# Cross-attention with layer norm, then a top-2 routed expert feed-forward layer

A Trainium2 kernel in raw Bass, and a series of changes to it. Each change is traced through the code, then its result is given.

The kernel runs 16 batches through a software pipeline: each step handles up to six batches at once, from measuring and projecting through attention and renormalising to routing and publishing. Meanwhile the tensor, scalar and vector engines turn the expert weights and split them into fp16 high and low parts in `w1hi`, `w1lo`, `w2hi` and `w2lo`; the tails of the last two first serve as scratch for setup data. Pool scatters token and row numbers into `slot_table`, which the sync engine first fills with padding entries. In the second phase 39 blocks load their entries, gather tokens, run both expert matmuls and scatter-add the results into `z_rows`, and a last layer norm produces the output. Everything is ordered by hand-written semaphore waits between the engines and the DMAs.

## The inputs

The reference program's inputs, by name, type and shape:

~~~text
x: float32 [16, 256, 256]
ctx_1024: float32 [16, 120, 256]
L0_xattn_Wq: float32 [256, 256]
L0_xattn_bq: float32 [256]
L0_xattn_Wk: float32 [256, 256]
L0_xattn_bk: float32 [256]
L0_xattn_Wv: float32 [256, 256]
L0_xattn_bv: float32 [256]
L0_ffn_Wr: float32 [8, 256]
L0_ffn_br: float32 [8]
L0_ffn_W1: float32 [8, 1024, 256]
L0_ffn_b1: float32 [8, 1024]
L0_ffn_W2: float32 [8, 256, 1024]
L0_ffn_b2: float32 [8, 256]
L0_ffn_ln_w: float32 [256]
L0_ffn_ln_b: float32 [256]
~~~

## The kernel

This version passes the check below. Parts that the changes do not touch are left out, as marked.

~~~python
from contextlib import ExitStack
import concourse.bass as bass
from concourse import mybir
F32 = mybir.dt.float32
F16 = mybir.dt.float16
BF16 = mybir.dt.bfloat16
I32 = mybir.dt.int32
U32 = mybir.dt.uint32
ALU = mybir.AluOpType
ACT = mybir.ActivationFunctionType
AX = mybir.AxisListType
P = 128
EPS_LN = 1e-5
EPS_FFN = 1e-12
W_SCALE = 64.0
def at_least(eng, sem, n):
    if not (isinstance(n, int) and n <= 0):
        eng.wait_ge(sem, n)
def alone(eng, sem, n, tally):
    if not (isinstance(n, int) and n <= 0):
        eng.wait_ge(sem, n)
        eng.sem_inc(tally, 1)
def build(nc, x, ctx_in, Wq, bq, Wk, bk, Wv, bv, Wr, br, W1, b1, W2, b2, ln_w, ln_b, out):
    NB, SQ, D = x.shape
    SK = ctx_in.shape[1]
    E, FF, _ = W1.shape
    KD = D // P
    KF = FF // P
    TJ = SQ // P
    NT = NB * TJ
    TOK = NB * SQ
    TOPK = 2
    TB = 2
    BT = TB * P
    FULL = TOPK * TOK // BT
    SHORT = E - 1
    BLOCKS = FULL + SHORT
    HALF = FULL // 2
    PER_EXPERT = TOK // P
    UNITS = E * PER_EXPERT + E * TB
    QUAD = 2
    SCALE = float(D) ** -0.5
    assert KD == 2 and TJ == 2 and NB == 2 * E and FULL % 4 == 0 and SHORT % 2 == 1 and SK <= P
    FIELDS = 3
    slot_table = nc.dram_tensor("slot_table", (UNITS * P, FIELDS), I32).ap()
    tokens_dram = nc.dram_tensor("tokens_dram", (TOK, D), F32).ap()
    z_rows = nc.dram_tensor("z_rows", (TOK + UNITS * P, D), F32).ap()
    x_v = x.rearrange("b (j p) d -> p b j d", p=P)
    out_v = out.rearrange("b (j p) d -> p b j d", p=P)
    ctx_v = ctx_in.rearrange("b s d -> s b d")
    w1_v = W1.rearrange("e (c p) d -> p e c d", p=P)
    w2_v = W2.rearrange("e (k p) f -> p e k f", p=P)
    tok_v = tokens_dram.rearrange("(b j p) d -> p b j d", p=P, j=TJ)
    z_v = z_rows[0:TOK, :].rearrange("(b j p) d -> p b j d", p=P, j=TJ)
    table_v = slot_table.rearrange("(t q) c -> t (q c)", q=P)
    with ExitStack() as stack:
        def sb(name, shape, dt=F32):
            return stack.enter_context(nc.sbuf_tensor(name, shape, dt))
        def sem(name):
            return stack.enter_context(nc.semaphore(name))
        def sem2(name):
            return [sem(f"{name}{i}") for i in range(2)]
        WE = KF * D
        w1hi = sb("w1hi", [P, E * WE], F16)
        w1lo = sb("w1lo", [P, E * WE], F16)
        w2hi = sb("w2hi", [P, E * WE], F16)
        w2lo = sb("w2lo", [P, E * WE], F16)
        x1 = sb("x1", [P, NB, TJ, D])
        ident = sb("ident", [P, P])
# ... lines 70 to 74 left out
        minus_half = sb("minus_half", [P, 2, TJ])
        ids = sb("ids", [P, NT * TOPK, 2], I32)
        mt = sb("mt", [P, KD, D])
        wv_ext = sb("wv_ext", [P, KD, D + 1])
# ... lines 79 to 84 left out
        stage = [sb(f"stage{i}", [P, KF * D]) for i in range(2)]
        late_lo = w2lo[:, (E - 2) * WE:].bitcast(F32)
        late_hi = w2hi[:, (E - 2) * WE:].bitcast(F32)
        wqkv = late_lo[:, 0:3 * KD * D].rearrange("p (w k d) -> p w k d", w=3, k=KD)
        wr_in = late_hi[0:E, 0:D]
        b1_in = late_hi[0:E * KF, D:D + P]
        bqk = sb("bqk", [P, 2, KD])
        bq_rep = late_hi[:, 512:512 + KD * P].rearrange("p (k q) -> p k q", k=KD)
        c_col = sb("c_col", [P, 1])
        PADS = -(-UNITS // P)
        pad_home = [late_hi[:, 1024:], late_hi[:, 1024 + FIELDS * P:], late_lo[:, 3 * KD * D:]]
        pad_rows = [pad_home[i][:, 0:FIELDS * P].bitcast(I32).rearrange("p (q c) -> p q c", c=FIELDS) for i in range(PADS)]
        ctx_sb = [sb(f"ctx_sb{i}", [P, D]) for i in range(2)]
        st = [sb(f"st{i}", [P, 2, TJ, 6]) for i in range(2)]
        mv = [sb(f"mv{i}", [P, 2, TJ, 2]) for i in range(2)]
        ve = [sb(f"ve{i}", [P, 2, TJ]) for i in range(2)]
        nmu = [sb(f"nmu{i}", [P, 2, TJ]) for i in range(2)]
        rn = [sb(f"rn{i}", [P, 2, 2, TJ]) for i in range(2)]
        xn = [sb(f"xn{i}", [P, TJ, D]) for i in range(2)]
        xn2 = [sb(f"xn2_{i}", [P, TJ, D]) for i in range(2)]
        xnt = sb("xnt", [P, KD, SQ])
        work = sb("work", [P, KD * SQ + 2 * KD * SK + 2 * D + 2 * SK + TJ * SK + TJ * P + 64])
        cut = [0]
        def piece(rows, cols):
            cut[0] += cols
            return work[0:rows, cut[0] - cols:cut[0]]
# ... lines 111 to 123 left out
        ix = sb("ix", [P, TJ, E], U32)
        ixf = sb("ixf", [P, TJ, TOPK])
        oh = sb("oh", [P, TJ, TOPK, E])
        chosen = sb("chosen", [P, TJ, E], BF16)
        seen = sb("seen", [P, E], BF16)
        slot_e = sb("slot_e", [P, TJ, E])
        prod = sb("prod", [P, TJ, TOPK, E])
        slotf = sb("slotf", [P, TJ * TOPK])
        slots = [sb(f"slots{i}", [P, TJ * TOPK], I32) for i in range(2)]
        rows_now = [sb(f"rows_now{i}", [P, TJ * TOPK, FIELDS], I32) for i in range(2)]
        leads = [rows_now[i][:, :, 2].bitcast(F32).rearrange("p (j k) -> p j k", k=TOPK) for i in range(2)]
        jota = sb("jota", [P, BLOCKS])
        passed = work[:, 0:BLOCKS * (E - 1)].rearrange("p (t e) -> p t e", e=E - 1)
        skipped = work[:, 1024:1024 + BLOCKS * (E - 1)].rearrange("p (t e) -> p t e", e=E - 1)
        cnt, units_i, odd_i = (work[:, 320 + E * i:320 + E * (i + 1)].bitcast(I32) for i in range(3))
        units, odd, even, ends, taken, rest, rest_ends, hops = (work[:, 400 + E * i:400 + E * (i + 1)] for i in range(8))
        spare = work[:, 480:481]
        eidf = work[:, 600:600 + BLOCKS]
        firstf = work[:, 700:700 + BLOCKS]
        rowf = work[:, 800:800 + BLOCKS]
        eid = sb("eid", [P, BLOCKS], I32)
        woff = sb("woff", [1, BLOCKS], I32)
        row = sb("row", [1, BLOCKS], I32)
        idx_f = work[:, E * D:E * D + FIELDS * TB * BLOCKS].rearrange("p (t j c) -> p t j c", j=TB, c=FIELDS)
        idx_all = work[:, E * D:E * D + FIELDS * TB * BLOCKS].bitcast(I32).rearrange("p (t j c) -> p t j c", j=TB, c=FIELDS)
        half_tanh = [sb(f"half_tanh{i}", [P, TB]) for i in range(2)]
        gates = [sb(f"gates{i}", [P, TB]) for i in range(2)]
        gidx = [sb(f"gidx{i}", [P, TB], I32) for i in range(2)]
        sidx = [sb(f"sidx{i}", [P, TB], I32) for i in range(2)]
        b1s = [sb(f"b1s{i}", [P, KF]) for i in range(2)]
        b2_bc = work[:, 0:E * D]
        lnw_bc, lnb_bc = ctx_sb[0], ctx_sb[1]
        xg, y_sb = xn, xn2
        xparts = xnt[:, :, :].rearrange("p k q -> p (k q)").bitcast(F16).rearrange("p (i k q) -> p i k q", i=2, k=KD)
        xhi, xlo = xparts[:, 0, :, :], xparts[:, 1, :, :]
# ... lines 159 to 161 left out
        def by_batch(t):
            return t[:, :].bitcast(F32).rearrange("p (b j d) -> p b j d", b=NB, j=TJ)
        z_all = by_batch(w1hi)
        zw_all = by_batch(w1lo)
        o_all = by_batch(w2hi)
        small = w2lo[:, :].bitcast(F32)
# ... lines 168 to 172 left out
        bank = [stack.enter_context(nc.psum_tensor(f"bank{i}", [P, 512], F32)) for i in range(8)]
        b_x = bank[0][:, :].rearrange("p (k q) -> p k q", k=KD)
        b_ctxt = bank[1][:, 0:KD * SK].rearrange("p (k s) -> p k s", k=KD)
        b_kt = bank[1][:, 256:256 + KD * SK].rearrange("p (k s) -> p k s", k=KD)
# ... lines 177 to 186 left out
        HB = len(f_h)
        def tiles(m):
            return 1 if isinstance(m, int) and m >= HALF else TB
        def landed(m):
            return 16 * (TB * HALF + m - HALF) if isinstance(m, int) and m > HALF else 16 * TB * m
# ... lines 192 to 277 left out
        N_SMALL = 6
        PEEL = 8
        GROUPS = 3
        LATE = 4
        SLOTS = (1, 3)
        ROUTED = 64
        def group_of(t, project, i):
            if project is not None and i < GROUPS:
                m, p = project
                return GROUPS * (2 * m + p) + i, (i + p) % 2, p, p, m, i, i == 0
            if not isinstance(t, int) or t <= NB:
                return None
            if t > NB + 4:
                r = t - NB - 3
            elif i in SLOTS:
                r, i = divmod(2 * (t - NB - 1) + SLOTS.index(i), 4)
            else:
                return None
            return GROUPS * NB + 4 * r + i, i % 2, r % 2, r // 2, 4 * (r % 2) + i, GROUPS, i == 0
        def late_groups(do, first, end):
            for n in range(first, end):
                do(NB + 5 + n // 4, None, n % 4)
        def steps(eng, step, last):
            def one(m, u):
                back = []
                for d in range(6):
                    t = 2 * m + u
                    inside = not isinstance(t, int) or 0 <= t - d < NB
                    back.append((m - (d + 1 - u) // 2, (u + d) % 2) if inside else None)
                step(2 * m + u, u, *back)
            for t in range(PEEL):
                one(t // 2, t % 2)
            with eng.Fori(PEEL // 2, NB // 2) as m:
                one(m, 0)
                one(m, 1)
            for t in range(NB, NB + last):
                one(t // 2, t % 2)
        @block.sync
        def _(sp):
            def load_rows_in(m, p):
                b = 2 * m + p
                at_least(sp, x_loaded[p], 16 * m)
                sp.dma_start(x1[:, bass.ds(b, 1), :, :].rearrange("p a j d -> p (a j) d"), x_v[:, bass.ds(b, 1), :, :].rearrange("p a j d -> p (a j) d")).then_inc(x_loaded[p], 16)
                at_least(sp, ctxt_mm, b - 1)
                sp.dma_start(ctx_sb[p][0:SK, :], ctx_v[:, bass.ds(b, 1), :].rearrange("p a d -> p (a d)")).then_inc(ctx_loaded[p], 16)
            def load_weights(m, p):
                b = 2 * m + p
                at_least(sp, w_mm, GROUPS * (b - 1))
                if p:
                    dst = stage[1][:, :].rearrange("p (k f) -> p k f", k=KD)[:, :, 0:GROUPS * 2 * P]
                    src = w2_v[:, bass.ds(m, 1), :, 0:GROUPS * 2 * P]
                else:
                    dst = stage[0][:, 0:GROUPS * 2 * D].rearrange("p (c d) -> p c d", d=D)
                    src = w1_v[:, bass.ds(m, 1), 0:GROUPS * 2, :]
                sp.dma_start(dst, src.rearrange("p a c d -> p (a c) d")).then_inc(w_loaded[p], 16)
            def load_late(r):
                sp.wait_ge(w_mm, GROUPS * (NB - 1) if r == 0 else GROUPS * NB + 4 * (r - 1))
                e = slice(4 * (r % 2), 4 * (r % 2) + 4)
                if r < 2:
                    dst = stage[r % 2][:, :].rearrange("p (e c d) -> p e c d", e=4, d=D)
                    src = w1_v[:, e, GROUPS * 2:, :]
                else:
                    dst = stage[r % 2][:, :].rearrange("p (e k f) -> p e k f", e=4, k=KD)
                    src = w2_v[:, e, :, GROUPS * 2 * P:]
                for a in range(4):
                    ins = sp.dma_start(dst[:, a], src[:, a]).then_inc(w_loaded[r % 2], 16)
# ... lines 344 to 346 left out
                sp.dma_start(bqk[:, 0, :], bq.rearrange("(k p) -> p k", p=P)).then_inc(small_loaded, 16)
                sp.dma_start(bqk[:, 1, :], bk.rearrange("(k p) -> p k", p=P)).then_inc(small_loaded, 16)
            sp.dma_start(wr_in, Wr).then_inc(small_loaded, 16)
            sp.dma_start(b1_in, b1.rearrange("e (c p) -> (e c) p", p=P)).then_inc(small_loaded, 16)
            sp.dma_start(bv_bc[:, :], bv.partition_broadcast(P)).then_inc(small_loaded, 16)
            sp.dma_start(br_bc[:, :], br.partition_broadcast(P)).then_inc(small_loaded, 16)
            load_rows_in(0, 0)
            load_weights(0, 0)
            load_rows_in(0, 1)
            sp.wait_ge(consts_pool, 1)
            for i in range(PADS):
                n = min(P, UNITS - i * P)
                sp.dma_start(table_v[i * P:i * P + n, :], pad_rows[i][0:n].rearrange("p q c -> p (q c)")).then_inc(table_blank, 16)
            load_weights(0, 1)
            def step(t, u, measure, project, attend, renorm, route, publish):
                ahead = measure is not None and not (isinstance(t, int) and t < 2)
                if ahead:
                    load_rows_in(*measure)
                if isinstance(t, int) and t in (NB, NB + 1, NB + 3):
                    load_late((NB, NB + 1, NB + 3).index(t))
                if route is not None:
                    mr, pr = route
                    r = 2 * mr + pr
                    sp.wait_ge(xn2_ready, r + 1)
                    sp.dma_start(tok_v[:, bass.ds(r, 1), :, :].rearrange("p a j d -> p (a j) d"), xn2[pr][:, :, :]).then_inc(xn2_stored[pr], 16)
                    sp.dma_start(z_v[:, bass.ds(r, 1), :, :].rearrange("p a j d -> p (a j) d"), xn2[pr][:, :, :]).then_inc(xn2_stored[pr], 16)
                if ahead:
                    load_weights(*measure)
            steps(sp, step, 4)
            load_late(3)
            sp.wait_ge(ctxt_mm, NB)
            sp.dma_start(lnb_bc[:, :], ln_b.partition_broadcast(P)).then_inc(shift_loaded, 16)
            for p in range(2):
                sp.wait_ge(published[p], ROUTED * NB // 2)
            sp.wait_ge(blocks_ready, 1)
            def load_rows(m, p):
                j = 2 * m + p
                at_least(sp, idx_loaded[p], 16 * m)
                tb = tiles(m)
                r = sp.value_load(row[0:1, bass.ds(j, 1)], min_val=0, max_val=UNITS - tb)
                sp.dma_start(idx_all[:, bass.ds(j, 1), 0:tb, :].rearrange("p a j c -> p (a j c)"),
                             slot_table[bass.ds(r * P, tb * P), :].rearrange("(p j) c -> p (j c)", j=tb)).then_inc(idx_loaded[p], 16)
            for p in range(2):
                load_rows(0, p)
            for p in range(2):
                load_rows(1, p)
            for p in range(2):
                sp.wait_ge(gathered[p], 16 * TB)
            sp.dma_start(b2_bc, b2.rearrange("e d -> (e d)").partition_broadcast(P)).then_inc(late_loaded, 16)
            sp.dma_start(lnw_bc[:, :], ln_w.partition_broadcast(P)).then_inc(late_loaded, 16)
            with sp.Fori(2, HALF) as m:
# ... lines 398 to 407 left out
                             z_v[:, s, :, :].rearrange("p b j d -> p (b j) d")).then_inc(z_loaded[q], 16)
            for q in range(NB // QUAD):
                s = slice(QUAD * q, QUAD * (q + 1))
                sp.wait_ge(o_ready, QUAD * (q + 1))
                sp.dma_start(out_v[:, s, :, :].rearrange("p b j d -> p (b j) d"),
                             o_all[:, s, :, :].rearrange("p b j d -> p (b j) d")).then_inc(stored, 16)
            sp.wait_ge(stored, 16 * (NB // QUAD))
        @block.gpsimd
        def _(pool):
            for i in range(PADS):
                nc.gpsimd.iota(pad_rows[i][:, :, 0], [[1, P]], base=0, channel_multiplier=0)
                nc.gpsimd.iota(pad_rows[i][:, :, 2], [[0, P]], base=0, channel_multiplier=0)
                ins = nc.gpsimd.iota(pad_rows[i][:, :, 1], [[1, P]], base=TOK + i * P * P, channel_multiplier=P)
            ins.then_inc(consts_pool, 1)
            nc.gpsimd.memset(ident[:, :], 0.0)
            nc.gpsimd.memset(before[:, :], 1.0)
            nc.gpsimd.memset(ones[:, :], 1.0)
            nc.gpsimd.memset(ones_bf[:, :], 1.0)
            nc.gpsimd.memset(seen[:, :], 0.0)
            nc.gpsimd.memset(minus_half[:, :, :], -0.5).then_inc(pool_self, 1)
            pool.wait_ge(pool_self, 1)
            nc.gpsimd.affine_select(out=ident[:, :], in_=ident[:, :], compare_op=ALU.not_equal, fill=1.0, base=0,
                                    pattern=[[-1, P]], channel_multiplier=1)
            nc.gpsimd.affine_select(out=before[:, :], in_=before[:, :], compare_op=ALU.is_gt, fill=0.0, base=0,
                                    pattern=[[1, P]], channel_multiplier=-1)
            nc.gpsimd.iota(iota8[:, :], [[1, E]], base=0, channel_multiplier=0, allow_small_or_imprecise_dtypes=True)
            nc.gpsimd.iota(slot0[:, :], [[TOK, E]], base=0, channel_multiplier=0, allow_small_or_imprecise_dtypes=True)
            nc.gpsimd.iota(jota[:, 0:FULL], [[TB, FULL]], base=0, channel_multiplier=0, allow_small_or_imprecise_dtypes=True)
            nc.gpsimd.iota(jota[:, FULL:], [[1, SHORT]], base=0, channel_multiplier=0, allow_small_or_imprecise_dtypes=True)
            nc.gpsimd.iota(ids[:, :, 0], [[P, NT], [0, TOPK]], base=0, channel_multiplier=1)
            nc.gpsimd.iota(ids[:, :, 1], [[P, NT], [0, TOPK]], base=0, channel_multiplier=1).then_inc(consts_pool, 1)
            tick = [1]
            def then_self(ins):
                tick[0] += 1
                ins.then_inc(pool_self, 1)
                pool.wait_ge(pool_self, tick[0])
            def norm(count, mean, var, nmu, ve, half, scale, shift, eps, ready):
                nc.gpsimd.tensor_scalar(nmu, mean, -1.0, None, ALU.mult)
                nc.gpsimd.tensor_scalar(ve, var, eps, None, ALU.add).then_inc(norm_self, 1)
                pool.wait_ge(norm_self, 2 * count + 1)
                nc.gpsimd.tensor_tensor(scale, ve, half, ALU.pow).then_inc(norm_self, 1)
                pool.wait_ge(norm_self, 2 * count + 2)
                nc.gpsimd.tensor_tensor(shift, nmu, scale, ALU.mult).then_inc(ready, 1)
            def step(t, u, measure, project, attend, renorm, route, publish):
                if measure is not None or renorm is not None:
                    w = slice(0 if measure is not None else 1, 2 if renorm is not None else 1)
                    at_least(pool, xn_ready, min(t - 1, NB) if isinstance(t, int) else t - 1)
                    at_least(pool, xn2_ready, t - 4)
                    alone(pool, stats_ready, t + 1, tally_pool)
                    norm(t, mv[u][:, w, :, 0], mv[u][:, w, :, 1], nmu[u][:, w, :], ve[u][:, w, :], minus_half[:, w, :],
                         rn[u][:, w, 0, :], rn[u][:, w, 1, :], EPS_LN, rn_ready)
                if publish is not None:
                    m, p = publish
                    b = 2 * m + p
                    n = TJ * TOPK
                    if isinstance(b, int) and b == 0:
                        pool.wait_ge(table_blank, 16 * PADS)
                    at_least(pool, published[p], ROUTED * m)
                    nc.gpsimd.tensor_copy(rows_now[p][:, :, 0:2], ids[:, bass.ds(b * n, n), :]).then_inc(rows_copied, 1)
                    pool.wait_ge(rows_copied, b + 1)
                    alone(pool, leads_ready, b + 1, tally_pool)
                    alone(pool, slots_ready, b + 1, tally_pool)
                    for a in range(n):
                        nc.gpsimd.indirect_dma_start(
                            out=slot_table, out_offset=bass.IndirectOffsetOnAxis(ap=slots[p][:, a:a + 1], axis=0),
                            in_=rows_now[p][:, a, :], in_offset=None).then_inc(published[p], 16)
            steps(pool, step, 5)
            def fetch(m, p):
                j = 2 * m + p
                e = pool.value_load(eid[0:1, bass.ds(j, 1)], min_val=0, max_val=E - 1)
                pool.wait_ge(idx_loaded[p], 16 * (m + 1))
                at_least(pool, gathered[p], landed(m))
                tb = tiles(m)
                nc.gpsimd.tensor_copy(gidx[p][:, 0:tb], idx_all[:, bass.ds(j, 1), 0:tb, 0].rearrange("p a j -> p (a j)")).then_inc(gidx_ready, 1)
                pool.wait_ge(gidx_ready, j + 1)
                alone(pool, xg_mm, j - 1, tally_pool)
                for t in range(tb):
                    nc.gpsimd.indirect_dma_start(
                        out=xg[p][:, t, :], out_offset=None, in_=tokens_dram,
                        in_offset=bass.IndirectOffsetOnAxis(ap=gidx[p][:, t:t + 1], axis=0)).then_inc(gathered[p], 16)
                at_least(pool, gelu_ready, HB * (j - 1))
                nc.gpsimd.tensor_copy(b1s[p][:, :], b1t[:, bass.ds(e * KF, KF)]).then_inc(b1_staged, 1)
            def give(m, p):
                j = 2 * m + p
                at_least(pool, scattered[p], landed(m))
                tb = tiles(m)
                nc.gpsimd.tensor_copy(sidx[p][:, 0:tb], idx_all[:, bass.ds(j, 1), 0:tb, 1].rearrange("p a j -> p (a j)")).then_inc(sidx_ready, 1)
                pool.wait_ge(sidx_ready, j + 1)
                if isinstance(m, int):
                    at_least(pool, scattered[1 - p], landed(m + p))
                else:
                    pool.wait_ge(scattered[1 - p], 16 * TB * (m + p))
                alone(pool, y_ready, j + 1, tally_pool)
                for t in range(tb):
                    nc.gpsimd.indirect_dma_start(
                        out=z_rows, out_offset=bass.IndirectOffsetOnAxis(ap=sidx[p][:, t:t + 1], axis=0),
                        in_=y_sb[p][:, t, :], in_offset=None, compute_op=ALU.add).then_inc(scattered[p], 16)
            pool.wait_ge(blocks_ready, 1)
# ... lines 506 to 531 left out
            def root(q):
                s = slice(QUAD * q, QUAD * (q + 1))
                pool.wait_ge(ve3_ready, q + 1)
                nc.gpsimd.tensor_tensor(rs3[:, s, :], ve3[:, s, :], half3, ALU.pow).then_inc(rs3_ready, 1)
            def add_rows(b):
                pool.wait_ge(zw_ready, b + 1)
                nc.gpsimd.tensor_tensor(o_all[:, b, :, :], zw_all[:, b, :, :], x1[:, b, :, :], ALU.add).then_inc(o_ready, 1)
            root(0)
            root(1)
            for q in range(2, NB // QUAD):
                for b in range(QUAD * (q - 2), QUAD * (q - 1)):
                    add_rows(b)
                root(q)
            for b in range(NB - 2 * QUAD, NB):
                add_rows(b)
        @block.tensor
        def _(pe):
            pe.wait_ge(consts_pool, 2)
            pe.wait_ge(proj_w_loaded, 48)
            wq, wk, wv = (wqkv[:, i, :, :] for i in range(3))
            for c in range(KD):
                for k in range(KD):
                    ins = nc.tensor.matmul(bank[c][:, 0:D], wk[:, k, c * P:(c + 1) * P], wq[:, k, :],
                                           start=(k == 0), stop=(k == KD - 1))
            ins.then_inc(setup_mm, 1)
            for k in range(KD):
                for c in range(KD):
# ... lines 559 to 578 left out
            def transpose_group(t, project, i):
                if group_of(t, project, i) is None:
                    return
                n, w, p, second_w, e, g, starts = group_of(t, project, i)
                if starts:
                    pe.wait_ge(w_loaded[p], 16 * (e + 1) if project is not None else 16 * (E + 4 * (second_w + 1)))
                at_least(pe, wlo_ready, n - 1)
                for q in range(4):
                    c, k = q // 2, q % 2
                    if project is not None:
                        c += 2 * g
                        col = k * FF + c * P if second_w else c * D + k * P
                    else:
                        col = (e % 4) * 4 * P + (k * 2 * P + c * P if second_w else c * D + k * P)
                    ins = nc.tensor.transpose(b_w[w][:, q * P:(q + 1) * P], stage[p][:, col:col + P], ident[:, :])
                ins.then_inc(w_mm, 1)
            def turned(out, src, count):
                for k in range(KD):
                    for j in range(TJ):
                        ins = nc.tensor.transpose(out[:, k, j * P:(j + 1) * P], src[:, j, k * P:(k + 1) * P], ident[:, :])
                ins.then_inc(count, 1)
            def step(t, u, measure, project, attend, renorm, route, publish):
# ... lines 601 to 622 left out
                if route is not None:
                    mr, pr = route
                    r = 2 * mr + pr
                    pe.wait_ge(xn2_ready, r + 1)
                    pe.wait_ge(xnt_ready, min(t - 1, NB) if isinstance(t, int) else t - 1)
                    turned(b_x, xn2[pr], x2t_mm)
                if project is not None:
                    pe.wait_ge(ctxt_ready, b + 1)
# ... lines 631 to 645 left out
                if project is not None:
                    pe.wait_ge(xn_ready, b + 1)
                    at_least(pe, xn2t_ready, b - 2)
                    turned(b_x, xn[p], xt_mm)
                if project is not None:
                    for c in range(KD):
                        for k in range(KD):
                            ins = nc.tensor.matmul(b_kt[:, c, :], mt[:, k, c * P:(c + 1) * P], ctxt[:, k, :],
                                                   start=(k == 0), stop=(k == KD - 1))
                    ins.then_inc(k_mm, 1)
                if attend is not None:
                    pe.wait_ge(exp_ready, a + 1)
                    for j in range(TJ):
                        ins = nc.tensor.transpose(b_pt[:, j, :], probs[:, j, :], ident[:, :])
                    ins.then_inc(pt_mm, 1)
                transpose_group(t, project, 1)
                if route is not None:
                    pe.wait_ge(xn2t_ready, r + 1)
                    at_least(pe, slot_self, 5 * r - 4)
                    for j in range(TJ):
                        for k in range(KD):
                            ins = nc.tensor.matmul(b_lg[:, j, :], xn2t[:, k, j * P:(j + 1) * P], wrt[:, k, :],
                                                   start=(k == 0), stop=(k == KD - 1))
                    ins.then_inc(lg_mm, 1)
                if attend is not None:
                    pe.wait_ge(pt_ready, a + 1)
                    at_least(pe, x1_ready, a)
                    for j in range(TJ):
                        ins = nc.tensor.matmul(b_o[:, j, :], pt[:, j, :], v_sb[pa], start=True, stop=True)
                    ins.then_inc(o_mm, 1)
                transpose_group(t, project, 2)
                transpose_group(t, project, 3)
            steps(pe, step, 5)
            pe.wait_ge(seen_ready, NB)
            pe.wait_ge(slots_ready, NB)
            nc.tensor.matmul(bank[5][:, 0:E], ones_bf[:, :], seen[:, :], start=True, stop=True).then_inc(count_mm, 1)
            late_groups(transpose_group, 0, 8)
            pe.wait_ge(blocks_ready, 1)
            def turn(m, p):
                j = 2 * m + p
                pe.wait_ge(gathered[p], landed(m + 1))
                at_least(pe, xlo_ready, j)
                for k in range(KD):
                    for t in range(tiles(m)):
                        ins = nc.tensor.transpose(f_x[:, k, t * P:(t + 1) * P], xg[p][:, t, k * P:(k + 1) * P], ident[:, :])
                ins.then_inc(xg_mm, 1)
            def weights_at(m, p):
                return pe.value_load(woff[0:1, bass.ds(2 * m + p, 1)], min_val=0, max_val=(E - 1) * WE)
            def up(m, p, at, after):
                j = 2 * m + p
                bt = tiles(m) * P
                pe.wait_ge(xlo_ready, j + 1)
                for c in range(KF):
# ... lines 699 to 704 left out
                    for k in range(KD):
                        col = bass.ds(at + (c * D + k * P), P)
                        nc.tensor.matmul(dst, w1hi[:, col], xhi[:, k, 0:bt], start=(k == 0), stop=False)
                        nc.tensor.matmul(dst, w1hi[:, col], xlo[:, k, 0:bt], start=False, stop=False)
                        ins = nc.tensor.matmul(dst, w1lo[:, col], xhi[:, k, 0:bt], start=False, stop=(k == KD - 1))
                    if c % 2 == 1:
                        ins.then_inc(h_mm, 1)
                return later
            def down(m, p, at, after=None, turned=None):
                j = 2 * m + p
                later = None
                at_least(pe, y_ready, j)
                for c in range(KF):
                    if c == KF // 2 and turned is not None:
                        turn(*turned)
                    if c % 2 == 0:
                        pe.wait_ge(split_ready, HB * j + c // 2 + 1)
                    if c == KF - 3 and after is not None:
                        later = weights_at(*after)
                    col = bass.ds(at + c * D, D)
                    for t in range(tiles(m)):
                        h = slice((c * tiles(m) + t) * P, (c * tiles(m) + t + 1) * P)
# ... lines 727 to 732 left out
            def pair(m):
                at = up(m, 1, weights_at(m, 1), (m, 0))
                at = down(m, 0, at, (m + 1, 0), turned=(m + 1, 0))
                at = up(m + 1, 0, at, (m, 1))
                down(m, 1, at, turned=(m + 1, 1))
            LAST = BLOCKS // 2 - 1
            turn(0, 0)
# ... lines 740 to 747 left out
            at = up(LAST, 1, weights_at(LAST, 1), (LAST, 0))
            at = down(LAST, 0, at, (LAST + 1, 0), turned=(LAST + 1, 0))
            at = up(LAST + 1, 0, at, (LAST, 1))
            down(LAST, 1, at)
            down(LAST + 1, 0, weights_at(LAST + 1, 0))
        @block.scalar
        def _(act):
# ... lines 755 to 760 left out
            nc.scalar.copy(wrt[:, :, :], bank[4][:, 0:KD * E].rearrange("p (k e) -> p k e", k=KD))
            nc.scalar.copy(b1t[:, :], bank[4][:, 64:64 + E * KF]).then_inc(setup_ev, 1)
            act.wait_ge(setup_mm, 5)
            nc.scalar.copy(wv_ext[:, :, D], bank[5][:, 0:2])
            nc.scalar.copy(g_col[:, :], bank[5][:, 2:4])
            nc.scalar.copy(c_col[:, :], bank[5][:, 4:5]).then_inc(setup_ev, 1)
            act.wait_ge(setup_ev, 3)
            nc.scalar.activation(ident_c[:, :], ident[:, :], ACT.Identity, scale=c_col[:, 0:1]).then_inc(setup_ev, 2)
            act.wait_ge(setup_ev, 5)
            act.wait_ge(table_blank, 16 * PADS)
            def high_part(t, project, i):
                if group_of(t, project, i) is None:
                    return
                n, w, p, second_w, e, g, starts = group_of(t, project, i)
                act.wait_ge(w_mm, n + 1)
                dst = w2hi if second_w else w1hi
                nc.scalar.activation(dst[:, bass.ds(e * WE + g * 512, 512)], b_w[w], ACT.Copy,
                                     scale=W_SCALE).then_inc(whi_ready, 1)
            def normalised(out, batch, u, which, done):
                for j in range(TJ):
                    ins = nc.scalar.activation(out[:, j, :], x1[:, bass.ds(batch, 1), j, :].rearrange("p a d -> p (a d)"),
                                               ACT.Identity, bias=rn[u][:, which, 1, j:j + 1], scale=rn[u][:, which, 0, j:j + 1])
                ins.then_inc(done, 1)
            def step(t, u, measure, project, attend, renorm, route, publish):
                if project is not None:
                    m, p = project
                    b = 2 * m + p
                    act.wait_ge(ctxt_mm, b + 1)
                    nc.scalar.copy(ctxt[:, :, :], b_ctxt).then_inc(ctxt_ready, 1)
                if route is not None:
                    mr, pr = route
                    r = 2 * mr + pr
                    act.wait_ge(x2t_mm, r + 1)
                    at_least(act, lg_mm, r)
                    nc.scalar.copy(xn2t[:, :, :], b_x).then_inc(xn2t_ready, 1)
                if attend is not None:
                    ma, pa = attend
                    a = 2 * ma + pa
                    act.wait_ge(max_ready, a + 1)
                    for j in range(TJ):
                        ins = nc.scalar.activation(probs[:, j, :], b_s[:, j, :], ACT.Exp, bias=neg[:, j:j + 1],
                                                   scale=SCALE, accum_out=psum_p[:, j:j + 1])
                    ins.then_inc(exp_ready, 1)
                high_part(t, project, 0)
                if project is not None:
                    act.wait_ge(xt_mm, b + 1)
                    nc.scalar.copy(xnt[:, :, :], b_x).then_inc(xnt_ready, 1)
                if project is not None:
                    act.wait_ge(k_mm, b + 1)
                    for c in range(KD):
                        ins = nc.scalar.activation(kt[:, c, :], b_kt[:, c, :], ACT.Identity, bias=g_col[:, c:c + 1])
                    ins.then_inc(kt_ready, 1)
                if attend is not None:
                    act.wait_ge(pt_mm, a + 1)
                    nc.scalar.copy(pt[:, :, :], b_pt).then_inc(pt_ready, 1)
                high_part(t, project, 1)
                if measure is not None:
                    mn, pn = measure
                    act.wait_ge(rn_ready, t + 1)
                    at_least(act, xt_mm, t - 1)
                    normalised(xn[pn], 2 * mn + pn, u, 0, xn_ready)
                high_part(t, project, 2)
                if renorm is not None:
                    ms, ps = renorm
                    n = 2 * ms + ps
                    act.wait_ge(rn_ready, t + 1)
                    at_least(act, x2t_mm, n - 1)
                    at_least(act, xn2_stored[ps], 32 * ms)
                    normalised(xn2[ps], n, u, 1, xn2_ready)
                high_part(t, project, 3)
# ... lines 831 to 834 left out
            def x_high(m, p):
                j = 2 * m + p
                act.wait_ge(xg_mm, j + 1)
                at_least(act, h_mm, HB * j)
                bt = tiles(m) * P
                nc.scalar.copy(xhi[:, :, 0:bt], f_x[:, :, 0:bt]).then_inc(xhi_ready, 1)
# ... lines 841 to 851 left out
            def lead_tanh(m, p):
                j = 2 * m + p
                act.wait_ge(idx_loaded[p], 16 * (m + 1))
                at_least(act, gates_ready, j - 1)
                nc.scalar.activation(half_tanh[p][:, 0:tiles(m)], idx_f[:, bass.ds(j, 1), 0:tiles(m), 2].rearrange("p a j -> p (a j)"),
                                     ACT.Tanh, scale=0.5).then_inc(tanh_ready, 1)
            def ahead(m1, p1, m2, p2):
                for q in range(HB):
                    gelu(m1, p1, q)
                lead_tanh(m1, p1)
                x_high(m2, p2)
# ... lines 863 to 878 left out
            def scale_rows(b):
                act.wait_ge(rs3_ready, b // QUAD + 1)
                act.wait_ge(zc_ready, b + 1)
                for j in range(TJ):
                    ins = nc.scalar.activation(zw_all[:, b, j, :], z_all[:, b, j, :], ACT.Identity, scale=rs3[:, b, j:j + 1])
                ins.then_inc(zw_ready, 1)
# ... lines 885 to 887 left out
        def _(dve):
            tick = [0]
            def chain(ins):
                tick[0] += 1
                ins.then_inc(dve_self, 1)
                dve.wait_ge(dve_self, tick[0])
            dve.wait_ge(small_loaded, 16 * N_SMALL)
            nc.vector.tensor_copy(bq_rep, bqk[:, 0, :].unsqueeze(2).to_broadcast([P, KD, P])).then_inc(bq_spread, 1)
            def low_part(t, project, i):
                if group_of(t, project, i) is None:
                    return
                n, w, p, second_w, e, g, starts = group_of(t, project, i)
                dve.wait_ge(whi_ready, n + 1)
                hi, lo = (w2hi, w2lo) if second_w else (w1hi, w1lo)
                col = bass.ds(e * WE + g * 512, 512)
                nc.vector.scalar_tensor_tensor(out=lo[:, col], in0=b_w[w], scalar=W_SCALE, in1=hi[:, col],
                                               op0=ALU.mult, op1=ALU.subtract).then_inc(wlo_ready, 1)
            def rows_of(batch, j):
                return x1[:, bass.ds(batch, 1), j, :].rearrange("p a d -> p (a d)")
            def step(t, u, measure, project, attend, renorm, route, publish):
# ... lines 908 to 981 left out
                if route is not None:
# ... lines 983 to 989 left out
                    dve.wait_ge(top_self, 5 * r + 3)
                    nc.vector.tensor_copy(ixf[:, :, :], ix[:, :, 0:TOPK]).then_inc(top_self, 1)
                low_part(t, project, 2)
                if route is not None:
# ... lines 994 to 1041 left out
            def x_low(m, p):
                j = 2 * m + p
                dve.wait_ge(xhi_ready, j + 1)
                bt = tiles(m) * P
                nc.vector.tensor_tensor(xlo[:, :, 0:bt], f_x[:, :, 0:bt], xhi[:, :, 0:bt], ALU.subtract).then_inc(xlo_ready, 1)
            def split(m, p, parts=range(HB)):
                j = 2 * m + p
                bt = tiles(m) * P
                for q in parts:
                    s = slice(q * 2 * bt, (q + 1) * 2 * bt)
                    dve.wait_ge(gelu_ready, HB * j + q + 1)
                    at_least(dve, y_mm, HB * (j - 1) + q + 1)
                    nc.vector.tensor_copy(hhi[:, s], h32[:, s]).then_inc(hhi_ready, 1)
                    dve.wait_ge(hhi_ready, HB * j + q + 1)
                    nc.vector.tensor_tensor(hlo[:, s], h32[:, s], hhi[:, s], ALU.subtract).then_inc(split_ready, 1)
# ... lines 1057 to 1073 left out
            def shift_rows(b):
                nc.vector.tensor_tensor(x1[:, bass.ds(b, 1), :, :].rearrange("p a j d -> p (a j) d"),
                                        x1[:, bass.ds(b, 1), :, :].rearrange("p a j d -> p (a j) d"),
                                        lnb_bc[:, :].unsqueeze(1).to_broadcast([P, TJ, D]), ALU.add).then_inc(x1_shifted, 1)
            def ahead(m1, p1, m2, p2):
                split(m1, p1, range(HB // 2))
                x_low(m2, p2)
                split(m1, p1, range(HB // 2, HB))
# ... lines 1082 to 1124 left out
            def center(b):
                for j in range(TJ):
                    ins = nc.vector.scalar_tensor_tensor(out=z_all[:, b, j, :], in0=z_all[:, b, j, :], scalar=mv3[:, b, j, 0:1],
                                                         in1=lnw_bc[:, :], op0=ALU.subtract, op1=ALU.mult)
                ins.then_inc(zc_ready, 1)
# ... lines 1130 to 1134 left out
_INS = ['x', 'ctx_1024', 'L0_xattn_Wq', 'L0_xattn_bq', 'L0_xattn_Wk', 'L0_xattn_bk', 'L0_xattn_Wv', 'L0_xattn_bv',
        'L0_ffn_Wr', 'L0_ffn_br', 'L0_ffn_W1', 'L0_ffn_b1', 'L0_ffn_W2', 'L0_ffn_b2', 'L0_ffn_ln_w', 'L0_ffn_ln_b']
_OUTS = [((16, 256, 256), 'float32')]
def kernel(**inputs):
# ... lines 1139 to 1144 left out
    for name in _INS:
        a = _np.ascontiguousarray(inputs[name])
        arrays[f"in_{name}_dram"] = a
        args.append(nc.dram_tensor(f"in_{name}_dram", a.shape, _mybir.dt.from_np(a.dtype), kind="ExternalInput").ap())
    for i, (shape, dtype) in enumerate(_OUTS):
        dt = _mybir.dt.from_np(_np.dtype(dtype))
        args.append(nc.dram_tensor(f"out_{i}_dram", shape, dt, kind="ExternalOutput").ap())
# ... lines 1152 to 1156 left out
~~~

## The check

Each version is built for the chip and then run in the instruction-level simulator with its race detector on. The run must end, and the outputs must be finite and agree with the reference within bounds. A version can fail by a data race (a PSUM bank conflict among them), a semaphore race, a deadlock, NaN or inf, wrong values, a read of memory that it has not written, or a refusal by the build. The simulator fills memory that was never written with NaN and refuses most reads of bytes that still belong to an earlier tile.

## Change 1, to the kernel above

~~~diff
--- before.py
+++ after.py
@@ -546,7 +546,7 @@
                 add_rows(b)
         @block.tensor
         def _(pe):
-            pe.wait_ge(consts_pool, 2)
+            pe.wait_ge(consts_pool, 1)
             pe.wait_ge(proj_w_loaded, 48)
             wq, wk, wv = (wqkv[:, i, :, :] for i in range(3))
             for c in range(KD):
~~~

The tensor engine's first wait on `consts_pool` now asks for a count of 1 instead of 2. Two things are to be checked: whether every tensor-engine read of `ident` and of the other Pool-written constants is ordered after the write, and whether the Pool instructions completed at the first `consts_pool` increment include all that the tensor engine's setup relies on.

The Pool block opens with three rounds of three iotas into `pad_rows[i]`, and `ins.then_inc(consts_pool, 1)` sits on the last of those nine. Behind it come `nc.gpsimd.memset(ident[:, :], 0.0)` and the `nc.gpsimd.affine_select(out=ident[:, :], ...)` that sets the diagonal. The second increment rides on the last `ids` iota, behind both. On the reading side `transpose_group` and `turned` pass `ident[:, :]` to every transpose. The tensor stream starts with the edited wait and then `pe.wait_ge(proj_w_loaded, 48)`, which counts loads. The `w_loaded[p]` wait in `transpose_group` counts loads too, and `load_weights(0, 0)` is issued above the sync engine's own `consts_pool` wait. None of these carries Pool's progress past the iotas.

At a count of 1 the completed Pool work is nine writes to `pad_rows`, which the sync engine stores. Nothing in it is an operand of a transpose. The tensor engine may therefore stream `ident` while the memset or the `affine_select` is still pending, so the tensor engine's read of `ident` races with Pool's write.

Verdict: it fails with a data race.

Result: the version failed with a data race.

~~~text
RaceCondition: Single-core race (core 0)
READ(ident) without proper synchronization with prior op WRITE(ident) which is Pool instruction #21, but this READ is only synchronized with Pool instructions through #14.
Prior Instruction I-547 :  PL TensorScalarAffineSelect out=[dt.float32@ident_set:[[128, 128], [1, 128]]] in=[R[Pool_val_1065353216_548], dt.float32@ident_set:[[128, 128], [1, 128]]] base=0 pattern=[[-1, 128]] channel_multiplier=1 compare_op=AluOpType.not_equal fill_value=nan 
Current Instruction I-1644 :  PE Matmult out=[dt.float32@bank2_set:[[512, 128], [1, 128]]] in=[dt.float32@ident_set:[[128, 128], [1, 128]], dt.float32@w2lo_set+7168:[[8192, 128], [1, 128]]] start_tensor_calc=True stop_tensor_calc=True is_transpose=True tile_size=(128, 128) tile_position=(0, 0) 
~~~

## Change 2, to the kernel above

~~~diff
--- before.py
+++ after.py
@@ -42,9 +42,10 @@
     SCALE = float(D) ** -0.5
     assert KD == 2 and TJ == 2 and NB == 2 * E and FULL % 4 == 0 and SHORT % 2 == 1 and SK <= P
     FIELDS = 3
-    slot_table = nc.dram_tensor("slot_table", (UNITS * P, FIELDS), I32).ap()
+    LINE = 16
+    slot_table = nc.dram_tensor("slot_table", (UNITS * P, LINE), I32).ap()
     tokens_dram = nc.dram_tensor("tokens_dram", (TOK, D), F32).ap()
-    z_rows = nc.dram_tensor("z_rows", (TOK + UNITS * P, D), F32).ap()
+    z_rows = nc.dram_tensor("z_rows", (TOK + P * P, D), F32).ap()
     x_v = x.rearrange("b (j p) d -> p b j d", p=P)
     out_v = out.rearrange("b (j p) d -> p b j d", p=P)
     ctx_v = ctx_in.rearrange("b s d -> s b d")
@@ -92,8 +93,7 @@
         bq_rep = late_hi[:, 512:512 + KD * P].rearrange("p (k q) -> p k q", k=KD)
         c_col = sb("c_col", [P, 1])
         PADS = -(-UNITS // P)
-        pad_home = [late_hi[:, 1024:], late_hi[:, 1024 + FIELDS * P:], late_lo[:, 3 * KD * D:]]
-        pad_rows = [pad_home[i][:, 0:FIELDS * P].bitcast(I32).rearrange("p (q c) -> p q c", c=FIELDS) for i in range(PADS)]
+        pad_rows = w1lo[:, (E - 2) * WE:].bitcast(I32).rearrange("p (q c) -> p q c", c=LINE)
         ctx_sb = [sb(f"ctx_sb{i}", [P, D]) for i in range(2)]
         st = [sb(f"st{i}", [P, 2, TJ, 6]) for i in range(2)]
         mv = [sb(f"mv{i}", [P, 2, TJ, 2]) for i in range(2)]
@@ -130,7 +130,7 @@
         prod = sb("prod", [P, TJ, TOPK, E])
         slotf = sb("slotf", [P, TJ * TOPK])
         slots = [sb(f"slots{i}", [P, TJ * TOPK], I32) for i in range(2)]
-        rows_now = [sb(f"rows_now{i}", [P, TJ * TOPK, FIELDS], I32) for i in range(2)]
+        rows_now = [sb(f"rows_now{i}", [P, TJ * TOPK, LINE], I32) for i in range(2)]
         leads = [rows_now[i][:, :, 2].bitcast(F32).rearrange("p (j k) -> p j k", k=TOPK) for i in range(2)]
         jota = sb("jota", [P, BLOCKS])
         passed = work[:, 0:BLOCKS * (E - 1)].rearrange("p (t e) -> p t e", e=E - 1)
@@ -353,11 +353,11 @@
             load_rows_in(0, 0)
             load_weights(0, 0)
             load_rows_in(0, 1)
-            sp.wait_ge(consts_pool, 1)
+            load_weights(0, 1)
+            sp.wait_ge(consts_pool, 2)
             for i in range(PADS):
                 n = min(P, UNITS - i * P)
-                sp.dma_start(table_v[i * P:i * P + n, :], pad_rows[i][0:n].rearrange("p q c -> p (q c)")).then_inc(table_blank, 16)
-            load_weights(0, 1)
+                sp.dma_start(table_v[i * P:i * P + n, :], pad_rows[0:n].rearrange("p q c -> p (q c)")).then_inc(table_blank, 16)
             def step(t, u, measure, project, attend, renorm, route, publish):
                 ahead = measure is not None and not (isinstance(t, int) and t < 2)
                 if ahead:
@@ -384,8 +384,8 @@
                 at_least(sp, idx_loaded[p], 16 * m)
                 tb = tiles(m)
                 r = sp.value_load(row[0:1, bass.ds(j, 1)], min_val=0, max_val=UNITS - tb)
-                sp.dma_start(idx_all[:, bass.ds(j, 1), 0:tb, :].rearrange("p a j c -> p (a j c)"),
-                             slot_table[bass.ds(r * P, tb * P), :].rearrange("(p j) c -> p (j c)", j=tb)).then_inc(idx_loaded[p], 16)
+                sp.dma_start(idx_all[:, bass.ds(j, 1), 0:tb, :].rearrange("p a j c -> p (a j) c"),
+                             slot_table[bass.ds(r * P, tb * P), 0:FIELDS].rearrange("(p j) c -> p j c", j=tb)).then_inc(idx_loaded[p], 16)
             for p in range(2):
                 load_rows(0, p)
             for p in range(2):
@@ -414,11 +414,6 @@
             sp.wait_ge(stored, 16 * (NB // QUAD))
         @block.gpsimd
         def _(pool):
-            for i in range(PADS):
-                nc.gpsimd.iota(pad_rows[i][:, :, 0], [[1, P]], base=0, channel_multiplier=0)
-                nc.gpsimd.iota(pad_rows[i][:, :, 2], [[0, P]], base=0, channel_multiplier=0)
-                ins = nc.gpsimd.iota(pad_rows[i][:, :, 1], [[1, P]], base=TOK + i * P * P, channel_multiplier=P)
-            ins.then_inc(consts_pool, 1)
             nc.gpsimd.memset(ident[:, :], 0.0)
             nc.gpsimd.memset(before[:, :], 1.0)
             nc.gpsimd.memset(ones[:, :], 1.0)
@@ -436,6 +431,11 @@
             nc.gpsimd.iota(jota[:, FULL:], [[1, SHORT]], base=0, channel_multiplier=0, allow_small_or_imprecise_dtypes=True)
             nc.gpsimd.iota(ids[:, :, 0], [[P, NT], [0, TOPK]], base=0, channel_multiplier=1)
             nc.gpsimd.iota(ids[:, :, 1], [[P, NT], [0, TOPK]], base=0, channel_multiplier=1).then_inc(consts_pool, 1)
+            nc.gpsimd.iota(pad_rows[:, :, 0], [[1, P]], base=0, channel_multiplier=0)
+            nc.gpsimd.iota(pad_rows[:, :, 2:], [[0, P], [0, LINE - 2]], base=0, channel_multiplier=0)
+            nc.gpsimd.iota(pad_rows[:, :, 1], [[1, P]], base=TOK, channel_multiplier=P).then_inc(consts_pool, 1)
+            for i in range(2):
+                nc.gpsimd.memset(rows_now[i][:, :, FIELDS:], 0)
             tick = [1]
             def then_self(ins):
                 tick[0] += 1
@@ -767,7 +767,6 @@
             act.wait_ge(setup_ev, 3)
             nc.scalar.activation(ident_c[:, :], ident[:, :], ACT.Identity, scale=c_col[:, 0:1]).then_inc(setup_ev, 2)
             act.wait_ge(setup_ev, 5)
-            act.wait_ge(table_blank, 16 * PADS)
             def high_part(t, project, i):
                 if group_of(t, project, i) is None:
                     return
@@ -782,6 +781,8 @@
                                                ACT.Identity, bias=rn[u][:, which, 1, j:j + 1], scale=rn[u][:, which, 0, j:j + 1])
                 ins.then_inc(done, 1)
             def step(t, u, measure, project, attend, renorm, route, publish):
+                if isinstance(t, int) and t == 4:
+                    act.wait_ge(table_blank, 16 * PADS)
                 if project is not None:
                     m, p = project
                     b = 2 * m + p
~~~

The change widens `slot_table` rows to `LINE` words, builds one shared `pad_rows` in the tail of `w1lo`, shrinks `z_rows`, and moves the `consts_pool` and `table_blank` waits. Two things are to be checked: whether `pad_rows` stays intact until the `table_blank` DMAs have read it, and whether padding entries repeated across units keep their gathers and scatters in bounds and away from real `z_rows` rows.

`pad_rows` covers 4096 fp16 columns of `w1lo`, that is 128 by 16 words in the columns of experts 6 and 7. Three iotas fill words 0, 2 to 15 and 1; the last carries the second `consts_pool` increment, for which the sync engine waits. By the Trainium skill's GPSIMD page a core starts an instruction after its share of the one before, so that count covers all three. `low_part` writes there only for `e` of 6 or more, first for batch 12, after `whi_ready` reaches 37. The scalar engine gets that far only past peeled step 4, where it waits for 48, three stores of 16. Those stores need only Pool's setup, so nothing circles and the bytes stay intact.

Word 0 is 0 to 127, below `TOK`. Word 1 peaks at 4096 + 127 + 127·128 = 20479, inside 20480 rows, and never falls below 4096, where `z_v` ends. Values repeat every 128 units, while a block loads at most two adjacent units, so one scatter's padding rows are distinct, and `give` starts a block's scatters only after those of all earlier blocks have landed. `rows_now` words from `FIELDS` on are zeroed, so each 16-word publish reads written bytes.

Verdict: it passes the check.

Result: the version passed the check.

## Change 3, on top of change 2

~~~diff
--- before.py
+++ after.py
@@ -546,7 +546,7 @@
                 add_rows(b)
         @block.tensor
         def _(pe):
-            pe.wait_ge(consts_pool, 2)
+            pe.wait_ge(consts_pool, 1)
             pe.wait_ge(proj_w_loaded, 48)
             wq, wk, wv = (wqkv[:, i, :, :] for i in range(3))
             for c in range(KD):
@@ -767,6 +767,7 @@
             act.wait_ge(setup_ev, 3)
             nc.scalar.activation(ident_c[:, :], ident[:, :], ACT.Identity, scale=c_col[:, 0:1]).then_inc(setup_ev, 2)
             act.wait_ge(setup_ev, 5)
+            act.wait_ge(table_blank, 16 * PADS)
             def high_part(t, project, i):
                 if group_of(t, project, i) is None:
                     return
@@ -781,8 +782,6 @@
                                                ACT.Identity, bias=rn[u][:, which, 1, j:j + 1], scale=rn[u][:, which, 0, j:j + 1])
                 ins.then_inc(done, 1)
             def step(t, u, measure, project, attend, renorm, route, publish):
-                if isinstance(t, int) and t == 4:
-                    act.wait_ge(table_blank, 16 * PADS)
                 if project is not None:
                     m, p = project
                     b = 2 * m + p
~~~

The tensor engine's `consts_pool` wait drops from 2 to 1, and the scalar engine's `table_blank` wait moves from step 4 to before its steps begin. Two things are to be checked: whether the `table_blank` DMAs can finish without any work the scalar engine does after that wait, and whether the first `consts_pool` increment follows every Pool-written constant the tensor engine reads.

The three `table_blank` stores follow `sp.wait_ge(consts_pool, 2)` on the sync engine. The loads printed just above them, `load_rows_in` and `load_weights` for batches 0 and 1, have thresholds of 16·0, `b - 1` and `GROUPS * (b - 1)`, all zero or negative, so `at_least` emits no wait. The second `consts_pool` increment is on the last `pad_rows` iota, and Pool's only wait ahead of it is `pool.wait_ge(pool_self, 1)`, fed by its own memset. So 3·16 = 48 arrives without the scalar engine. Its wait then stands before the first `high_part`, and `low_part` waits for `whi_ready`, so no weight write reaches `pad_rows` early.

The first `consts_pool` increment is on the last `ids` iota. Ahead of it stand the memsets and selects of `ident` and `before`, and the memsets of `ones`, `ones_bf` and `seen`. Each Q7 core starts an instruction only after finishing its share of the one before, so this completion covers them all. Behind it in Pool's setup come only `pad_rows`, which the sync engine stores, and the `rows_now` memsets, used by Pool's scatters. The tensor engine's constants are complete at 1.

Verdict: it passes the check.

Result: the version passed the check.

## Change 4, on top of change 2

~~~diff
--- before.py
+++ after.py
@@ -546,7 +546,7 @@
                 add_rows(b)
         @block.tensor
         def _(pe):
-            pe.wait_ge(consts_pool, 2)
+            pe.wait_ge(consts_pool, 1)
             pe.wait_ge(proj_w_loaded, 48)
             wq, wk, wv = (wqkv[:, i, :, :] for i in range(3))
             for c in range(KD):
@@ -653,12 +653,14 @@
                             ins = nc.tensor.matmul(b_kt[:, c, :], mt[:, k, c * P:(c + 1) * P], ctxt[:, k, :],
                                                    start=(k == 0), stop=(k == KD - 1))
                     ins.then_inc(k_mm, 1)
+                    pe.wait_ge(xn_ready, b + 1)
+                    at_least(pe, xn2t_ready, b - 2)
+                    turned(b_x, xn[p], xt_mm)
                 if attend is not None:
                     pe.wait_ge(exp_ready, a + 1)
                     for j in range(TJ):
                         ins = nc.tensor.transpose(b_pt[:, j, :], probs[:, j, :], ident[:, :])
                     ins.then_inc(pt_mm, 1)
-                transpose_group(t, project, 1)
                 if route is not None:
                     pe.wait_ge(xn2t_ready, r + 1)
                     at_least(pe, slot_self, 5 * r - 4)
@@ -667,13 +669,13 @@
                             ins = nc.tensor.matmul(b_lg[:, j, :], xn2t[:, k, j * P:(j + 1) * P], wrt[:, k, :],
                                                    start=(k == 0), stop=(k == KD - 1))
                     ins.then_inc(lg_mm, 1)
+                transpose_group(t, project, 2)
                 if attend is not None:
                     pe.wait_ge(pt_ready, a + 1)
                     at_least(pe, x1_ready, a)
                     for j in range(TJ):
                         ins = nc.tensor.matmul(b_o[:, j, :], pt[:, j, :], v_sb[pa], start=True, stop=True)
                     ins.then_inc(o_mm, 1)
-                transpose_group(t, project, 2)
                 transpose_group(t, project, 3)
             steps(pe, step, 5)
             pe.wait_ge(seen_ready, NB)
~~~

The tensor engine's `consts_pool` wait becomes 1, a `turned(b_x, xn[p], xt_mm)` block is added after `k_mm`, the `transpose_group` call for group 1 goes, and group 2 moves earlier. Two things are to be checked: whether `w_mm` still counts every group that `high_part` and `load_weights` wait for, and whether `xt_mm` rises once per batch with `b_x` held until `xnt` is copied.

`group_of` numbers a batch's groups `GROUPS * (2 * m + p) + i` for `i` of 0 to 2, `transpose_group` adds one to `w_mm` per call, and `high_part` waits for `n + 1`. Without the call for group 1 a batch adds at most two, while three are expected. By batch 1 this closes into a stall: group 2 there has `n` = 5 and needs `wlo_ready` at 4, but `w_mm` at 3 lets only three low parts through. That is a second fault. It is met later, since batch 0's `xnt` copy stands before `high_part(t, project, 1)` in the scalar stream.

For batch 0 the existing `turned(b_x, xn[p], xt_mm)` raises `xt_mm` to 1. That opens `act.wait_ge(xt_mm, b + 1)`, and the scalar engine reads `b_x`, which is `bank[0]`. The tensor engine meanwhile finishes the `k_mm` matmuls and reaches the added block. There `xn_ready` at 1 is already met, a threshold of `b - 2` = -2 emits no wait, and `xnt_ready` is not asked for. The second `turned` writes `bank[0]` while the copy reads it. The Trainium skill's PSUM page calls this a bank collision that corrupts the read.

Verdict: it fails with a data race.

Result: the version failed with a data race.

~~~text
PsumBankConflict: PSUM bank conflict (core 0): Activation READ(bank0) and the earlier PE WRITE(bank0) both use PSUM bank 0, partitions 0-31, and nothing orders them: the earlier instruction is PE instruction #43 and engine Activation is only synchronized with PE instructions through #35. Two engines may not access one 2048-byte PSUM bank within the same 32-partition quadrant at the same time, reads included and whether or not their bytes overlap (here partitions 0-127 on PE and 0-127 on Activation): the bank is one single-ported RAM per partition and the hardware does not arbitrate. On trn2 the NEFF runs to completion and NRT reports TRAINIUM_NC_ERROR_TYPE_PSUM_COLLISION (NRT_EXEC_COMPLETED_WITH_ERR, code 1004), a colliding read can return corrupted data and a colliding Activation or DVE write is mostly dropped; measured for every pairing of a PE write, an Activation read or write and a DVE read or write in one block, clean across quadrants and across banks. Order the two with a semaphore wait, or put them on different banks. (neuron-cc's scheduler fences such pairs, in a pass concourse does not run; Tile serializes the accesses to each PSUM bank.)
[cut]
~~~
